# A change to a kernel

A Trainium2 kernel in raw Bass. Each change is traced through the code before it is run; then its result is given, and at the end why.

## The inputs

From the reference program:

~~~python
kernel_name = 'mk_decoder_postln_d1_seqx_r4_8a495b'
~~~

The reference program's inputs, by name, type and shape:

~~~text
x: float32 [4, 512, 256]
ctx_1024: float32 [4, 1601, 256]
L0_attn_in_proj_w: float32 [768, 256]
L0_attn_in_proj_b: float32 [768]
L0_attn_out_proj_w: float32 [256, 512]
L0_attn_out_proj_b: float32 [256]
L0_attn_dyn_w: float32 [240, 256]
L0_attn_dyn_b: float32 [240]
L0_xattn_w_q: float32 [256, 1024]
L0_xattn_w_kv: float32 [256, 2048]
L0_xattn_w_out: float32 [1024, 256]
L0_xattn_b_out: float32 [256]
L0_ffn_Wg: float32 [256, 8]
L0_ffn_W1: float32 [8, 256, 512]
L0_ffn_b1: float32 [8, 512]
L0_ffn_W2: float32 [8, 512, 256]
L0_ffn_b2: float32 [8, 256]
~~~

## The kernel

This version passes the check below. Parts that the changes do not touch are left out, as marked.

~~~python
from contextlib import ExitStack
import concourse.bass as bass
from concourse import mybir
P = 128
F32 = mybir.dt.float32
F32R = mybir.dt.float32r
U32 = mybir.dt.uint32
ALU = mybir.AluOpType
ACT = mybir.ActivationFunctionType
AX = mybir.AxisListType
B, N, E = 4, 512, 256
EC = E // P
NC = N // P
M = 1601
SH_, SD = 16, 16
TAPS, PAD_L = 15, 7
XH, XD = 16, 64
PAIRS = XH // 2
QUADS = XH // 4
MT = (M + P - 1) // P
M_LAST = M - (MT - 1) * P
CW = 402
KC0 = [0, CW, 2 * CW, M - CW]
NE, HID, TOPK = 8, 512, 2
HC = HID // P
QKV = 3 * E
DYN = SH_ * TAPS
ALLW = QKV + DYN
HALF = ALLW // 2
EPS = 1e-5
def sems(ctx, nc, names):
    return {n: ctx.enter_context(nc.semaphore(n)) for n in names.split()}
# ... lines 33 to 60 stand in the diff
        tap = sb("tap", [P, B, SH_, TAPS])
        tmx = sb("tmx", [P, B, SH_])
        tden = sb("tden", [P, B, SH_])
        cprod = sb("cprod", [P, B, E])
        csum = sb("csum", [P, 2, E])
        cat = sb("cat", [P, B, 2 * E])
        cat_hi = sb("cat_hi", [P, 2, 2 * E], F32R)
        cat_lo = sb("cat_lo", [P, 2, 2 * E], F32R)
# ... lines 69 to 75 left out
        ps_qkv = ctx.enter_context(nc.psum_tensor("ps_qkv", [P, 2, 512], F32))
        ps_cat = ctx.enter_context(nc.psum_tensor("ps_cat", [P, 512], F32))
        ps_q = ctx.enter_context(nc.psum_tensor("ps_q", [P, B, E], F32))
        ps_w = ctx.enter_context(nc.psum_tensor("ps_w", [P, 512], F32))
        wgt = ps_w[:, 0:B * B * SH_].rearrange("p (t i h) -> p t i h", t=B, i=B)
        mx, den = (ps_w[:, (B + j) * B * SH_:(B + j + 1) * B * SH_].rearrange("p (t h) -> p t h", t=B) for j in range(2))
        ps_out = ctx.enter_context(nc.psum_tensor("ps_out", [P, 512], F32))
        ps_x1 = ctx.enter_context(nc.psum_tensor("ps_x1", [P, 512], F32))
# ... lines 84 to 90 stand in the diff
        def run(steps, order):
            for c in range(NC + 2):
                for name in order.split():
                    step, d = steps[name[0]]
                    if (0 if d < 1 else 1) <= c + d < NC:
                        if len(name) > 1:
                            step(c + d, int(name[1:]))
                        else:
                            step(c + d)
        @block.sync
        def _(sp):
# ... lines 102 to 105 left out
            for c in range(NC):
# ... lines 107 to 111 left out
                if c == 0:
                    sp.dma_start(bias[:, 0:QKV], a["b_in"].broadcast_to([P, QKV])).then_inc(s["b_in"], 16)
                    sp.dma_start(bias[:, QKV:ALLW], a["b_dyn"].broadcast_to([P, DYN])).then_inc(s["b_in"], 16)
                    sp.dma_start(X[:], a["x"].rearrange("(t p) e -> p t e", p=P)).then_inc(s["res_in"], 16)
# ... lines 116 to 118 left out
            for n in range(NC * B):
                c, t = n // B, n % B
                sp.wait_ge(s["x1_hi_done"], n + 1)
                sp.dma_start(x1_hi[t][:, :, c * P:(c + 1) * P], x1s_hi[:, n % 2].bitcast(F32)).then_inc(x1_out[n % 2], 16)
                sp.wait_ge(s["x1_lo_done"], n + 1)
                sp.dma_start(x1_lo[t][:, :, c * P:(c + 1) * P], x1s_lo[:, n % 2].bitcast(F32)).then_inc(x1_out[n % 2], 16)
            for q in x1_out:
                sp.wait_ge(q, 16 * NC * B)
        @block.gpsimd
        def _(pool):
            pool.memset(ones[:], 1.0)
            pool.memset(neghalf[:], -0.5)
            pool.memset(ident[:], 0.0).then_inc(s["pstep"], 1)
            pool.wait_ge(s["pstep"], 1)
            nc.gpsimd.affine_select(out=ident[:], in_=ident[:], compare_op=ALU.not_equal, fill=1.0, base=0,
                                    pattern=[[-1, P]], channel_multiplier=1).then_inc(s["const_ready"], 1)
            def split_x(c):
                pool.wait_ge(s["x_hi_done"], c + 1)
                nc.gpsimd.tensor_tensor(xT_lo[:, c % 2], xT[:, c % 2], xT_hi[:, c % 2].bitcast(F32),
                                        ALU.subtract).then_inc(s["x_lo_done"], 1)
# ... lines 139 to 154 left out
            def deviation(c):
# ... lines 156 to 159 left out
                nc.gpsimd.tensor_scalar(shift[:], mv[:, :, 0], -1.0, None, ALU.mult).then_inc(s["shift_half"], 1)
                pool.wait_ge(s["rstd_done"], c + 1)
                pool.wait_ge(s["shift_half"], c + 1)
                nc.gpsimd.tensor_tensor(shift[:], shift[:], rstd[:], ALU.mult).then_inc(s["shift_done"], 1)
            split_x(0)
            split_x(1)
            for c in range(NC):
                logits = qkv[:, c % 2, :, QKV:ALLW].rearrange("p t (h k) -> p t h k", k=TAPS)
                pool.wait_ge(s["tap_max"], c + 1)
                for t in range(B):
                    ins = nc.gpsimd.tensor_tensor(tap[:, t], logits[:, t],
                                                  tmx[:, t].unsqueeze(2).broadcast_to([P, SH_, TAPS]), ALU.subtract)
                ins.then_inc(s["tap_sub"], 1)
                pool.wait_ge(s["tap_inv"], c + 1)
                for t in range(B):
                    ins = nc.gpsimd.tensor_tensor(tap[:, t], tap[:, t],
                                                  tden[:, t].unsqueeze(2).broadcast_to([P, SH_, TAPS]), ALU.mult)
                ins.then_inc(s["tap_w"], 1)
                pool.wait_ge(s["tap_w"], c + 1)
                for t in range(B):
                    conv(c, t)
                    if t == 1 and c + 2 < NC:
# ... lines 182 to 187 stand in the diff
            pe.wait_ge(s["fold_in"], 48)
            for kc in range(EC):
                for ec in range(EC):
                    ins = nc.tensor.matmul(ps_qkv[:, kc, 0:DYN], wv_nat[:, ec, kc * P:(kc + 1) * P], dynT[:, ec],
                                           start=ec == 0, stop=ec == EC - 1)
            ins.then_inc(s["fold_mm"], 1)
            pe.wait_ge(s["step"], 3)
            for ec in range(EC):
# ... lines 196 to 198 left out
            def project(c, t):
# ... lines 200 to 202 left out
                for h in range(2):
# ... lines 204 to 206 left out
                    else:
                        pe.wait_ge(s["qkv_ready"], 2 * (n - 1) + h + 1)
# ... lines 209 to 219 left out
                    nc.tensor.matmul(ps_qkv[:, h, 0:HALF], sel[:], bias2[:, h * HALF:(h + 1) * HALF],
                                     start=False, stop=True).then_inc(s["qkv_mm"], 1)
            def turn_cat(c, t):
# ... lines 223 to 233 left out
            def project_out(c, t):
# ... lines 235 to 239 left out
                need(pe, s["y_ready"], n)
                for q, (cc, ww) in enumerate(((cat_hi, wo_hi), (cat_lo, wo_hi), (cat_hi, wo_lo))):
                    for j in range(2 * EC):
                        ins = nc.tensor.matmul(ps_out[:, 0:E], cc[:, n % 2, j * P:(j + 1) * P], ww[:, j],
                                               start=q == 0 and j == 0, stop=False)
                nc.tensor.matmul(ps_out[:, 0:E], sel[:], bo2[:], start=False, stop=True).then_inc(s["out_mm"], 1)
            def turn_x1(c, t):
                n = B * c + t
                pe.wait_ge(s["x1_done"], n + 1)
                need(pe, s["x1_lo_done"], n)
                for k in range(EC):
# ... lines 251 to 260 stand in the diff
                act.wait_ge(x_in[c % 2], 16 * EC * (c // 2 + 1))
                if c >= 2:
                    act.wait_ge(s["qkv_mm"], 2 * B * (c - 1))
                nc.scalar.copy(xT_hi[:, c % 2], xT[:, c % 2]).then_inc(s["x_hi_done"], 1)
            def exp_taps(c):
                act.wait_ge(s["tap_sub"], c + 1)
                nc.scalar.activation(tap[:], tap[:], ACT.Exp).then_inc(s["tap_exp"], 1)
# ... lines 268 to 270 left out
            def high_cat(c, t):
                n = B * c + t
                act.wait_ge(s["cat_tr"], n + 1)
                need(act, s["out_mm"], n - 1)
                nc.scalar.copy(cat_hi[:, n % 2], ps_cat[:]).then_inc(s["cat_hi_done"], 1)
            def high_x1(c, t):
                n = B * c + t
                act.wait_ge(s["x1_tr"], n + 1)
                if n >= 2:
                    act.wait_ge(x1_out[n % 2], 32 * (n // 2))
                nc.scalar.copy(x1s_hi[:, n % 2], ps_x1[:, 0:E].rearrange("p (k n) -> p k n", k=EC))\
                    .then_inc(s["x1_hi_done"], 1)
            def take(c, t):
# ... lines 284 to 287 left out
                for h in range(2):
                    act.wait_ge(s["qkv_mm"], 2 * n + h + 1)
                    nc.scalar.copy(qkv[:, c % 2, t, h * HALF:(h + 1) * HALF], ps_qkv[:, h, 0:HALF])\
                        .then_inc(s["qkv_ready"], 1)
            def give_queries(c):
                act.wait_ge(s["qkv_ready"], 2 * B * (c + 1))
                need(act, s["q_used"], c)
                nc.scalar.copy(ps_q[:], qkv[:, c % 2, :, 0:E]).then_inc(s["q_ready"], 1)
            def normalise(c):
                act.wait_ge(s["shift_done"], c + 1)
# ... lines 298 to 303 stand in the diff
            act.wait_ge(s["fold_evac"], 1)
            nc.scalar.copy(w_hi[:, :, QKV:ALLW], w_raw[:, :, QKV:ALLW]).then_inc(s["w_hi_done"], 1)
            act.wait_ge(s["step"], 2)
            nc.scalar.copy(sel[:], sel_raw[:])
            act.wait_ge(s["fold_evac"], 2)
            nc.scalar.copy(bias2[:], bias[:]).then_inc(s["bias_hi"], 1)
            for t in range(B):
                take(0, t)
            give_queries(0)
            split_x(1)
            act.wait_ge(s["wo_in"], 16)
            nc.scalar.copy(wo_hi[:], wo_raw[:]).then_inc(s["w_hi_done"], 1)
# ... lines 316 to 323 stand in the diff
            def link(ins):
                done[0] += 1
                ins.then_inc(s["step"], 1)
                dve.wait_ge(s["step"], done[0])
            link(nc.vector.memset(sel_raw[:], 0.0))
            nc.vector.memset(sel_raw[0:1], 1.0)
            link(nc.vector.memset(sel_raw[32:33], 1.0))
# ... lines 331 to 336 left out
            nc.vector.tensor_copy(w_raw[:, :, QKV:ALLW], ps_qkv[:, :, 0:DYN]).then_inc(s["fold_evac"], 1)
# ... lines 338 to 341 left out
            for part, cols in enumerate((slice(0, QKV), slice(QKV, ALLW))):
                dve.wait_ge(s["w_hi_done"], part + 1)
                nc.vector.tensor_tensor(w_lo[:, :, cols], w_raw[:, :, cols], w_hi[:, :, cols].bitcast(F32),
                                        ALU.subtract).then_inc(s["w_lo_done"], 1)
# ... lines 346 to 358 left out
            def tap_maxima(c):
                dve.wait_ge(s["qkv_ready"], 2 * B * (c + 1))
                logits = qkv[:, c % 2, :, QKV:ALLW].rearrange("p t (h k) -> p t h k", k=TAPS)
                nc.vector.tensor_reduce(tmx[:], logits, AX.X, ALU.max).then_inc(s["tap_max"], 1)
            def attend(c, part):
                k, v = (qkv[:, c % 2, :, j * E:(j + 1) * E] for j in (1, 2))
                if part == 0:
                    need(dve, s["attn_done"], c)
                    dve.wait_ge(s["q_ready"], c + 1)
# ... lines 368 to 370 left out
                    ins.then_inc(s["q_used"], 1)
                    dve.wait_ge(s["q_used"], c + 1)
                elif part == 1:
# ... lines 374 to 376 left out
                    nc.vector.tensor_tensor(sc[:], sc[:], mx.unsqueeze(2).broadcast_to([P, B, B, SH_]),
                                            ALU.subtract).then_inc(s["score_sub"], 1)
# ... lines 379 to 401 left out
            def low_cat(c, t):
                n = B * c + t
                dve.wait_ge(s["cat_hi_done"], n + 1)
                nc.vector.tensor_tensor(cat_lo[:, n % 2], ps_cat[:], cat_hi[:, n % 2].bitcast(F32),
                                        ALU.subtract).then_inc(s["cat_lo_done"], 1)
            def residual(c, t):
# ... lines 408 to 410 left out
                elif t == 0:
                    dve.wait_ge(s["x1_done"], n)
                dve.wait_ge(s["out_mm"], n + 1)
                nc.vector.tensor_tensor(y[:, t], ps_out[:, 0:E], X[:, t * NC + c], ALU.add).then_inc(s["y_ready"], 1)
                dve.wait_ge(s["y_ready"], n + 1)
# ... lines 416 to 418 left out
            def statistics(c):
                for t in range(B):
                    ins = nc.vector.bn_aggr(mv[:, t], st[:, t])
                ins.then_inc(s["var_ready"], 1)
            def low_x1(c, t):
                n = B * c + t
                dve.wait_ge(s["x1_hi_done"], n + 1)
                if n >= 2:
# ... lines 427 to 441 stand in the diff
    return [[("MX", p, c, h, q) for h in range(2)] for c in range(4) for q in range(NC)]
# ... lines 443 to 457 stand in the diff
    def some(k):
        for _ in range(k):
            if maxima:
                steps.extend(maxima.pop(0))
    for t in range(MT):
        some(MX_BEFORE[t])
        steps.append(("S", p, t))
        some(MX_BEHIND[t])
        before, behind = more.get(t, ((), ()))
        steps.extend(before)
        if t % 2 == 1 and t >= 3:
            steps += [("PV", p, t - 3), ("PV", p, t - 2)]
        steps.extend(behind)
# ... lines 471 to 480 left out
        for t, (before, behind) in part.items():
# ... lines 482 to 484 left out
def one_round(first=False, batch_ends=False, last=False):
    own = {1: ([], [("K", 1, 2), ("K", 1, 3)])}
    loads = {0: ([], ([] if last else [("LDB",)]) + [("LDA",)]), 10: ([], [("WA",)])}
    if batch_ends:
        loads = join(loads, {0: ([], [("LDC",)]), 2: ([], [("X1",)]), 5: ([], [("CX", 0)]), 8: ([], [("CX", 1)])})
    tail = [("SH", 1)] + ([] if last else first_keys(0))
    steps = block(0, join(own, loads, {} if first else chain(1, 1)), maxima_of(1), tail)
# ... lines 492 to 499 left out
class Count:
    def __init__(self, before, steps, prev):
        self.before, self.here, self.prev, self.jobs, self.njobs = before, {}, prev, {}, 0
        self.prologue = not prev
        self.total = {}
        for st in steps:
            for k in self.keys(st, None):
                self.total[k] = self.total.get(k, 0) + 1
# ... lines 508 to 517 left out
    def start(self):
        self.njobs = 0
    def of(self, key):
        return self.before.get(key, 0) + self.here.get(key, 0)
    def slot(self):
        return self.njobs % RING
    def job(self, st):
        if st in self.jobs:
            slot, n = self.jobs[st]
            return slot, self.before.get("ring%d" % slot, 0) + n
        slot, n = self.prev[st]
        return slot, self.before.get("ring%d" % slot, 0) + n
# ... lines 530 to 536 left out
def walk(eng, handle):
    def run(i, steps, before, prev):
        n = Count(before, steps, prev)
        n.start()
        for st in steps:
            handle(i, n, st)
            n.take(st)
        return n
# ... lines 545 to 557 left out
    with eng.Fori(0, QUADS - 2) as j:
        run(QUADS * (B - 1) + 1 + j, inner, before(3 * (B - 1) + j, B - 1), left)
    run(QUADS * B - 1, one_round(last=True), before(3 * B - 1, B - 1), left)
WA_W = EC * (P + P + 2 * P) + 2 * E
WB_W = EC * 2 * P
class FirstLoads:
    def __init__(self, nc, ctx):
        self.ctx_raw, self.wa_raw, self.wb_raw = (
            ctx.enter_context(nc.sbuf_tensor(n, shape, F32))
            for n, shape in (("ctx_raw", [P, EC, M]), ("wa_raw", [P, WA_W]), ("wb_raw", [P, WB_W])))
        self.xbo = ctx.enter_context(nc.sbuf_tensor("xbo", [P, E], F32))
        self.sems = sems(ctx, nc, "ctx_in wa_in wb_in xbo_in")
    def start(self, sp, a):
        sp.dma_start(self.ctx_raw[:], a["ctxT"][0].rearrange("(k p) m -> p k m", p=P))\
            .then_inc(self.sems["ctx_in"], 16)
# ... lines 573 to 578 stand in the diff
    def __init__(self, nc, ctx):
        def sb(name, shape):
            return ctx.enter_context(nc.sbuf_tensor("ex_" + name, shape, F32, side="right"))
        self.raw = [sb(f"raw{u}", [P, WW]) for u in range(STG)]
        self.b1c, self.wg, self.b2_raw = sb("b1c", [P, NE, HC]), sb("wg", [P, EC, NE]), sb("b2_raw", [NE, E])
        self.sems = sems(ctx, nc, "raw_in0 raw_in1 small_in")
        self.raw_in = [self.sems[f"raw_in{u}"] for u in range(STG)]
    def load(self, sp, a, e):
        sp.dma_start(self.raw[e % STG][:], a["pack_e"][e][:, 0:WW]).then_inc(self.raw_in[e % STG], 16)
    def start(self, sp, a):
        sp.dma_start(self.wg[:], a["Wg"].rearrange("(k p) e -> p k e", p=P)).then_inc(self.sems["small_in"], 16)
        sp.dma_start(self.b2_raw[:], a["b2"]).then_inc(self.sems["small_in"], 16)
        sp.dma_start(self.b1c[:], a["pack_e"][:, :, WW:].rearrange("e p c -> p e c")).then_inc(self.sems["small_in"], 16)
        for e in range(STG):
            self.load(sp, a, e)
def cross_attention(nc, a, X, consts, loads, ahead, x1_hi, x1_lo):
    ctx_raw, wa_raw, wb_raw = loads.ctx_raw, loads.wa_raw, loads.wb_raw
    ident, ones = consts["ident"], consts["ones"]
# ... lines 597 to 609 stand in the diff
        row_one = sb("row_one", [P, P], F32R)
        v = sb("v", [P, MT, 4 * XD])
        pexp = sb("pexp", [P, NPB, 2, N])
        total = [sb(f"total{p}", [P, 2, N]) for p in range(2)]
        parts = sb("parts", [P, 2, NC, 4])
        negmax = sb("negmax", [P, NC, P])
        pv_sb, sums, inv, att = (sb(x, [P, N]) for x in ("pv_sb", "sums", "inv", "att"))
        att_hi, att_lo = sb("att_hi", [P, N], F32R), sb("att_lo", [P, N], F32R)
        ps_s = ctx.enter_context(nc.psum_tensor("ps_s", [P, 2, 2, N], F32))
        ps_pv = ctx.enter_context(nc.psum_tensor("ps_pv", [P, N], F32))
        ps_ring = ctx.enter_context(nc.psum_tensor("ps_ring", [P, RING, 512], F32))
        s = sems(ctx, nc, "ones_set zero_set scores_ready exp_done pv_done add_done pv_copied att_ready "
                          "k_hi_done q_hi_done shift_ready x1_in ctx_hi_done ctx_lo_done "
                          "wa_hi_done wa_lo_done wb_hi_done wb_lo_done att_done att_hi_done bias_added filled0 filled1 filled2 "
                          "drained0 drained1 drained2 inv_ready")
        s.update(loads.sems)
        filled = [s[f"filled{r}"] for r in range(RING)]
        drained = [s[f"drained{r}"] for r in range(RING)]
# ... lines 628 to 651 left out
        def _(sp):
            def handle(i, n, st):
# ... lines 654 to 656 left out
                if kind == "LDC":
                    need(sp, s["ctx_lo_done"], n.of("CX"))
                    sp.dma_start(ctx_raw[:], a["ctxT"][bass.ds(next_batch(i), 1)]
                                 .rearrange("b (k p) m -> p (b k) m", p=P)).then_inc(s["ctx_in"], 16)
                elif kind == "LDA":
                    need(sp, s["wa_lo_done"], n.of("WA"))
                    sp.dma_start(wa_raw[:], a["pack_a"][bass.ds(pack_at(i), 1)].rearrange("b p w -> p (b w)"))\
                        .then_inc(s["wa_in"], 16)
                elif kind == "LDB":
                    need(sp, s["wb_lo_done"], n.of("WB"))
                    sp.dma_start(wb_raw[:], a["pack_b"][bass.ds(pack_at(i), 1)].rearrange("b p w -> p (b w)"))\
                        .then_inc(s["wb_in"], 16)
                elif kind == "X1":
                    if not n.prologue:
                        slot, c = n.job(("K", 1, 3))
                        sp.wait_ge(filled[slot], c)
# ... lines 673 to 679 stand in the diff
            def take_bank(n):
                r = n.slot()
                need(pe, drained[r], n.of("ring%d" % r))
                return r
            def project(out, terms):
                for q, (w, x) in enumerate(terms):
                    ins = nc.tensor.matmul(out, w, x, start=q == 0, stop=q == len(terms) - 1)
                return ins
            def handle(i, n, st):
                kind = st[0]
                if kind == "S":
                    p, t = st[1:]
                    if t == 0:
                        r, c = n.job(("SH", p))
                        pe.wait_ge(drained[r], c)
# ... lines 695 to 702 left out
                elif kind == "PV":
                    p, t = st[1:]
                    if t == 0:
                        need(pe, s["pv_copied"], n.of("COPY"))
                        if p == 0:
                            r, c = n.job(("V", MT - 1))
                            pe.wait_ge(drained[r], c)
                    pe.wait_ge(s["exp_done"], n.of("PV") + 1)
                    m, buf = rows(t), pexp_buffer(t)
                    for h in range(2):
                        at = (2 * p + h) * XD
                        ins = nc.tensor.matmul(ps_pv[half(h), :], v[0:m, t, at:at + XD], pexp[0:m, buf, h, :],
                                               start=t == 0, stop=t == MT - 1)
                    ins.then_inc(s["pv_done"], 1)
                elif kind == "K":
                    p, c = st[1:]
# ... lines 719 to 728 stand in the diff
                    project(ps_ring[:, r, 0:CW], terms).then_inc(filled[r], 1)
                elif kind == "Q":
                    p = st[1]
                    r = take_bank(n)
                    pe.wait_ge(s["x1_in"], 32 * n.of("X1"))
                    terms = [(w_kq(wh, p, 1, k), (xh if ch else xl)[:, k, :])
                             for wh, ch in ((1, 1), (0, 1), (1, 0)) for k in range(EC)]
                    project(ps_ring[:, r, :], terms).then_inc(filled[r], 1)
# ... lines 737 to 744 stand in the diff
                    nc.tensor.matmul(ps_ring[:, r, 0:CW], q_hi[p][half(h), q * P:(q + 1) * P],
                                     k_hi[p][half(h), KC0[c]:KC0[c] + CW], start=True, stop=True)\
                        .then_inc(filled[r], 1)
                elif kind == "SH":
                    r = take_bank(n)
                    pe.wait_ge(s["shift_ready"], 2 * (n.of("SH") + 1))
                    for q in range(NC):
                        ins = nc.tensor.matmul(ps_ring[:, r, q * P:(q + 1) * P], negmax[:, q, :], ident[:],
                                               start=True, stop=True)
                    ins.then_inc(filled[r], 1)
                elif kind == "V":
# ... lines 756 to 758 left out
                    terms = [((ctx_hi if ch else ctx_lo)[:, k, ms], w_a(wa_hi if wh else wa_lo, 2, k))
                             for wh, ch in ((1, 1), (0, 1), (1, 0)) for k in range(EC)]
                    project(ps_ring[0:m, r, 0:4 * XD], terms).then_inc(filled[r], 1)
# ... lines 762 to 769 left out
                elif kind == "OP":
# ... lines 771 to 773 left out
                    for q in range(2):
                        cs = slice((2 * j + q) * P, (2 * j + q + 1) * P)
                        terms = [(att_hi[:, cs], w_out(wa_hi, p)), (att_lo[:, cs], w_out(wa_hi, p)),
# ... lines 777 to 784 left out
        def _(act):
            def handle(i, n, st):
                kind = st[0]
                if kind == "S":
                    p, t = st[1:]
                    act.wait_ge(s["scores_ready"], n.of("S") + 1)
                    m, buf, prev = rows(t), pexp_buffer(t), user_before(p, t)
                    first = n.before.get("S", 0)
# ... lines 793 to 796 left out
                elif kind == "PV" and st[2] == MT - 1:
                    act.wait_ge(s["pv_done"], n.of("PV") + 1)
                    need(act, s["att_done"], n.of("R2"))
                    nc.scalar.copy(pv_sb[:], ps_pv[:]).then_inc(s["pv_copied"], 1)
                elif kind == "K":
# ... lines 802 to 804 left out
                    skip = 3 * CW - KC0[3] if c == 3 else 0
                    nc.scalar.copy(k_hi[p][:, KC0[c] + skip:KC0[c] + CW], ps_ring[:, r, skip:CW])\
                        .then_inc(s["k_hi_done"], 1)
                elif kind == "Q":
# ... lines 809 to 811 left out
                    nc.scalar.copy(q_hi[p][:], ps_ring[:, r, :]).then_inc(s["q_hi_done"], 1)
                elif kind == "RS":
# ... lines 814 to 816 left out
                    nc.scalar.copy(sums[:], ps_ring[:, r, :]).then_inc(drained[r], 1)
                elif kind == "R3":
                    act.wait_ge(s["att_done"], n.of("R3") + 1)
                    nc.scalar.copy(att_hi[:], att[:]).then_inc(s["att_hi_done"], 1)
                elif kind == "SH":
# ... lines 822 to 824 left out
                    nc.scalar.copy(q_neg[p][:], ps_ring[:, r, :]).then_inc(drained[r], 1)
                elif kind == "V":
# ... lines 827 to 829 left out
                    nc.scalar.copy(v[0:rows(t), t, :], ps_ring[0:rows(t), r, 0:4 * XD]).then_inc(drained[r], 1)
                elif kind == "CX":
                    k = st[1]
                    act.wait_ge(s["ctx_in"], 16 * n.of("LDC"))
# ... lines 834 to 836 left out
                    nc.scalar.copy(ctx_hi[:, k], ctx_raw[:, k]).then_inc(s["ctx_hi_done"], 1)
                elif kind == "WA":
                    act.wait_ge(s["wa_in"], 16 * n.of("LDA"))
                    nc.scalar.copy(wa_hi[:], wa_raw[:]).then_inc(s["wa_hi_done"], 1)
                elif kind == "WB":
                    act.wait_ge(s["wb_in"], 16 * n.of("LDB"))
                    nc.scalar.copy(wb_hi[:], wb_raw[:]).then_inc(s["wb_hi_done"], 1)
            walk(act, handle)
        def add(eng, engine, n, st):
# ... lines 846 to 849 left out
            first = pexp[0:m, b0] if t == 1 else total[p][0:m]
            engine.tensor_tensor(total[p][0:m], first, pexp[0:m, buf], ALU.add).then_inc(s["add_done"], 1)
# ... lines 852 to 854 left out
        def _(pool):
            def handle(i, n, st):
# ... lines 857 to 866 left out
                elif kind == "CX" and st[1] == 0:
                    k = st[1]
                    pool.wait_ge(s["ctx_hi_done"], n.of("CX") + 1)
                    nc.gpsimd.tensor_tensor(ctx_lo[:, k], ctx_raw[:, k], ctx_hi[:, k].bitcast(F32), ALU.subtract)\
                        .then_inc(s["ctx_lo_done"], 1)
                elif kind == "WA":
                    pool.wait_ge(s["wa_hi_done"], n.of("WA") + 1)
                    nc.gpsimd.tensor_tensor(wa_lo[:], wa_raw[:], wa_hi[:].bitcast(F32), ALU.subtract)\
                        .then_inc(s["wa_lo_done"], 1)
                elif kind == "WB":
                    pool.wait_ge(s["wb_hi_done"], n.of("WB") + 1)
                    nc.gpsimd.tensor_tensor(wb_lo[:], wb_raw[:], wb_hi[:].bitcast(F32), ALU.subtract)\
                        .then_inc(s["wb_lo_done"], 1)
            walk(pool, handle)
        @block.vector
        def _(dve):
# ... lines 883 to 889 left out
            def handle(i, n, st):
# ... lines 891 to 893 left out
                elif kind == "CX" and st[1] == 1:
                    dve.wait_ge(s["ctx_hi_done"], n.of("CX") + 1)
                    nc.vector.tensor_tensor(ctx_lo[:, 1], ctx_raw[:, 1], ctx_hi[:, 1].bitcast(F32), ALU.subtract)\
                        .then_inc(s["ctx_lo_done"], 1)
                elif kind == "K":
                    p, c = st[1:]
                    r = n.slot()
                    skip = 3 * CW - KC0[3] if c == 3 else 0
                    cols = slice(KC0[c] + skip, KC0[c] + CW)
                    dve.wait_ge(s["k_hi_done"], n.of("K") + 1)
                    nc.vector.tensor_tensor(k_lo[p][:, cols], ps_ring[:, r, skip:CW],
                                            k_hi[p][:, cols].bitcast(F32), ALU.subtract).then_inc(drained[r], 1)
                elif kind == "Q":
                    p = st[1]
                    r = n.slot()
                    dve.wait_ge(s["q_hi_done"], n.of("Q") + 1)
                    nc.vector.tensor_tensor(q_lo[p][:], ps_ring[:, r, :], q_hi[p][:].bitcast(F32), ALU.subtract)\
                        .then_inc(drained[r], 1)
                elif kind == "MX":
# ... lines 913 to 915 left out
                    nc.vector.tensor_reduce(parts[:, h, q, c:c + 1], ps_ring[:, r, 0:CW], AX.X, ALU.max)\
                        .then_inc(drained[r], 1)
                elif kind == "SH":
                    p = st[1]
                    r, c = n.job(("MX", p, 3, 1, NC - 1))
                    dve.wait_ge(drained[r], c)
# ... lines 922 to 924 left out
                elif kind == "R1":
                    if st[2] == 0:
                        r, c = n.job(("RS", st[1]))
                        dve.wait_ge(drained[r], c)
# ... lines 929 to 931 left out
                elif kind == "R2":
                    dve.wait_ge(s["inv_ready"], n.of("R1"))
                    dve.wait_ge(s["pv_copied"], n.of("R2") + 1)
# ... lines 935 to 940 left out
                elif kind == "OP":
# ... lines 942 to 947 left out
                    nc.vector.tensor_tensor(xs, ps_ring[:, r, :], xs, ALU.add).then_inc(drained[r], 1)
# ... lines 949 to 952 left out
def experts(nc, a, X, consts, ahead, out):
    ident, ones, neghalf = consts["ident"], consts["ones"], consts["neghalf"]
    T = B * NC
# ... lines 956 to 958 left out
    with ExitStack() as ctx:
        def sb(name, shape, dt=F32):
            return ctx.enter_context(nc.sbuf_tensor("ex_" + name, shape, dt))
        w_hi = sb("w_hi", [P, NE, WW], F32R)
        w_lo = sb("w_lo", [P, NE, WW], F32R)
# ... lines 964 to 979 left out
        run = sb("run", [P, NE, T])
# ... lines 981 to 985 left out
        place = sb("place", [P, T, NE])
# ... lines 987 to 1000 left out
        sel = sb("sel", [P, 2, P], F32R)
# ... lines 1002 to 1012 left out
        s = sems(ctx, nc, "w_hi_done lo_pool lo_dve var_ready rstd_half rstd_ready shift_half shift_ready x_done x2_out xT_tr "
# ... lines 1014 to 1033 left out
        def _(sp):
            for b in range(B):
                sp.wait_ge(s["x_done"], NC * (b + 1))
# ... lines 1037 to 1043 left out
            for b in range(B):
                for j in range(TOPK):
                    src = ybuf[j * B * N + b * N:j * B * N + (b + 1) * N].rearrange("(t p) e -> p t e", p=P)
                    sp.dma_start(back[:, j * T + NC * b:j * T + NC * (b + 1), :], src).then_inc(back_in[b], 16)
            for b in range(B):
                sp.wait_ge(s["fdone"], NC * (b + 1))
                sp.dma_start(out[b].rearrange("(t p) e -> p t e", p=P), X[:, tiles(b), :]).then_inc(s["stored"], 16)
            sp.wait_ge(s["stored"], 16 * B)
        @block.gpsimd
        def _(pool):
# ... lines 1054 to 1064 left out
            for b in range(B):
# ... lines 1066 to 1071 left out
                nc.gpsimd.tensor_scalar(shift[:, tiles(b)], mv[:, tiles(b), 0], -1.0, None, ALU.mult)\
                    .then_inc(s["shift_half"], 1)
                pool.wait_ge(s["rstd_ready"], b + 1)
                pool.wait_ge(s["shift_half"], b + 1)
# ... lines 1076 to 1105 left out
            def add_first(b):
                for t in range(NC * b, NC * (b + 1)):
                    pool.wait_ge(s["first_scaled"], t + 1)
                    nc.gpsimd.tensor_tensor(X[:, t], X[:, t], back[:, t], ALU.add).then_inc(s["first_added"], 1)
# ... lines 1110 to 1126 left out
        def _(pe):
            pe.wait_ge(ahead.sems["small_in"], 48)
# ... lines 1129 to 1167 left out
            def first_layer(q):
# ... lines 1169 to 1174 left out
                terms = [(x, w, k) for x, w in ((xb_hi, w_hi), (xb_lo, w_hi), (xb_hi, w_lo)) for k in range(EC)]
# ... lines 1176 to 1188 left out
            def second_layer(q):
# ... lines 1190 to 1193 left out
                terms = [(h, w, c) for h, w in ((h_hi, w_hi), (h_hi, w_lo), (h_lo, w_hi)) for c in range(HC)]
# ... lines 1195 to 1212 left out
        def _(act):
            act.wait_ge(s["zero_set"], 1)
            nc.scalar.copy(bx[:], zero[:, 0:1].broadcast_to([P, HID + E]))
            def take_weights(e):
                act.wait_ge(raw_in[e % STG], 16 * (e // STG + 1))
                nc.scalar.copy(w_hi[:, e], w_raw[e % STG][:]).then_inc(s["w_hi_done"], 1)
            def normalise(b, ready, sem):
# ... lines 1220 to 1223 left out
            def take_turned(b):
                for t in range(NC * b, NC * (b + 1)):
                    act.wait_ge(s["xT_tr"], t + 1)
                    need(act, s["gate_mm"], t - 1)
                    nc.scalar.copy(xT_f[:, t % 2].rearrange("p k n -> p (k n)"), ps_x[:, t % 2, 0:E]).then_inc(s["xT_act"], 1)
# ... lines 1229 to 1241 left out
            act.wait_ge(ahead.sems["small_in"], 48)
            nc.scalar.copy(bx[0:NE, HID:HID + E], b2_raw[:]).then_inc(s["b_hi_done"], 1)
            act.wait_ge(s["b1_tr"], 1)
            nc.scalar.copy(bx[0:NE, 0:HID], ps_y[0:NE, 1, :]).then_inc(s["b_hi_done"], 1)
            def take_x(q):
                act.wait_ge(s["xb_tr"], q + 1)
                need(act, s["h_mm"], q - 1)
                nc.scalar.copy(xb_hi[:, q % 2], ps_x[:, q % 2, 0:E]).then_inc(s["xb_hi_done"], 1)
                need(act, s["y_mm"], q - 1)
                nc.scalar.copy(sel[:, q % 2], pick[:, q:q + 1].bitcast(F32).broadcast_to([P, P])).then_inc(s["sel_done"], 1)
            def take_h(q):
                act.wait_ge(s["h_mm"], q + 1)
                need(act, s["h_tr"], q - 1)
                nc.scalar.copy(h_f[:, q % 2], ps_h[:, q % 2]).then_inc(s["h_copied"], 1)
# ... lines 1256 to 1279 left out
        def _(dve):
            done = [0]
            def link(ins):
                done[0] += 1
                ins.then_inc(s["step"], 1)
                dve.wait_ge(s["step"], done[0])
            nc.vector.memset(zero[:], 0.0).then_inc(s["zero_set"], 1)
            def statistics(t0, sem):
# ... lines 1288 to 1308 left out
            nc.vector.tensor_tensor(probs[:], logits, over_experts(gred[:]), ALU.subtract).then_inc(s["gate_sub"], 1)
# ... lines 1310 to 1388 left out
            nc.vector.tensor_tensor(bx[LO:LO + NE, 0:HID], ps_y[0:NE, 1, :], bx[0:NE, 0:HID].bitcast(F32),
                                    ALU.subtract).then_inc(s["b_ready"], 1)
            nc.vector.tensor_tensor(bx[LO:LO + NE, HID:HID + E], b2_raw[:], bx[0:NE, HID:HID + E].bitcast(F32),
                                    ALU.subtract).then_inc(s["b_ready"], 1)
# ... lines 1393 to 1418 left out
            for b in range(B):
                for t in range(NC * b, NC * (b + 1)):
                    dve.wait_ge(s["first_added"], t + 1)
                    ins = nc.vector.scalar_tensor_tensor(out=X[:, t], in0=back[:, T + t], scalar=norm[:, t, 1:2], in1=X[:, t],
                                                         op0=ALU.mult, op1=ALU.add)
                link(ins)
                statistics(NC * b, s["fvar"])
def build(nc, a, out):
    with ExitStack() as ctx:
        X = ctx.enter_context(nc.sbuf_tensor("X", [P, B * NC, E], F32))
        consts = {n: ctx.enter_context(nc.sbuf_tensor(n, [P, P], F32)) for n in ("ident", "ones", "neghalf")}
        x1_hi = nc.dram_tensor("x1_hi", [B, P, EC, N], F32, kind="Internal").ap()
# ... lines 1431 to 1437 stand in the diff
def layout(i):
    import numpy as np
    f = {k: np.asarray(v) for k, v in i.items()}
    q, k = f["L0_xattn_w_q"], f["L0_xattn_w_kv"][:, :XH * XD]
    v, o = f["L0_xattn_w_kv"][:, XH * XD:], f["L0_xattn_w_out"]
    def cols(w, quad, pair=None):
        lo = quad * 4 * XD if pair is None else (quad * 2 + pair) * 2 * XD
        w = w[:, lo:lo + (4 if pair is None else 2) * XD]
        return w.reshape(EC, P, -1).transpose(1, 0, 2).reshape(P, -1)
# ... lines 1447 to 1449 left out
    pack_a = np.stack([np.concatenate([cols(k, n, 0), cols(q, n, 0), cols(v, n), rows(j, 0), rows(j, 1)], 1)
                       for j, n in enumerate(nxt)])
    pack_b = np.stack([np.concatenate([cols(k, n, 1), cols(q, n, 1)], 1) for n in nxt])
# ... lines 1453 to 1480 left out
~~~

## The check

Each version is built for the chip and then run in the instruction-level simulator with its race detector on. The run must end, and the outputs must be finite and agree with the reference within bounds. A version can fail by a data race, a semaphore race, a deadlock, NaN or inf, wrong values, a read of memory that it has not written, or a refusal by the build. The simulator fills memory that was never written with NaN and refuses most reads of bytes that still belong to an earlier tile. The race detector takes semaphore waits and drains, with what follows from them, as order. Queue order serves between TensorE's matmuls and transposes, except in the row-tile case below; on another engine it does not order a compute instruction's write after an earlier compute instruction's read, whatever the distance. It also counts as data races, when nothing orders them, two engines on one PSUM bank and 32-partition quadrant, reads included; two matmuls from different row tiles of one tiling mode into one bank and quadrant; and two Pool instructions in which different Q7 cores both read or both write the same 16 partitions, the cores being counted from each operand's start partition. A wait on an engine's compute instruction covers its earlier compute instructions. Most reads of SBUF or PSUM bytes last written under another tensor's name are refused, padding included.

## Change 1, to the kernel above

~~~diff
--- before.py
+++ after.py
@@ -33,28 +33,30 @@
 def need(eng, sem, value):
     if not isinstance(value, int) or value > 0:
         eng.wait_ge(sem, value)
-def self_attention(nc, a, X, consts, loads, x1_hi, x1_lo):
+def self_attention(nc, a, X, consts, loads, first, x1_hi, x1_lo):
     ident, ones, neghalf = consts["ident"], consts["ones"], consts["neghalf"]
     with ExitStack() as ctx:
         def sb(name, shape, dt=F32):
             return ctx.enter_context(nc.sbuf_tensor("sa_" + name, shape, dt))
         w_raw = sb("w_raw", [P, EC, ALLW])
-        w_hi = sb("w_hi", [P, EC, ALLW], F32R)
-        w_lo = sb("w_lo", [P, EC, ALLW], F32R)
         wv_nat = sb("wv_nat", [P, EC, E])
         dynT = sb("dynT", [P, EC, DYN])
         bv_col = sb("bv_col", [P, EC])
         bv_wide = sb("bv_wide", [P, EC, P])
         bias = sb("bias", [P, ALLW])
         wo_raw = sb("wo_raw", [P, 2 * EC, E])
-        wo_hi = sb("wo_hi", [P, 2 * EC, E], F32R)
-        wo_lo = sb("wo_lo", [P, 2 * EC, E], F32R)
         bo = sb("bo", [P, E])
-        sel_raw, sel = sb("sel_raw", [P, P]), sb("sel", [P, P], F32R)
-        bias2, bo2 = sb("bias2", [P, ALLW], F32R), sb("bo2", [P, E], F32R)
+        sel_raw = sb("sel_raw", [P, P])
         xT = sb("xT", [P, 2, EC, B, P])
         xT_hi = sb("xT_hi", [P, 2, EC, B, P], F32R)
         xT_lo = sb("xT_lo", [P, 2, EC, B, P], F32R)
+        w_hi = sb("w_hi", [P, EC, ALLW], F32R)
+        w_lo = sb("w_lo", [P, EC, ALLW], F32R)
+        bias2 = sb("bias2", [P, ALLW], F32R)
+        wo_hi = sb("wo_hi", [P, 2 * EC, E], F32R)
+        wo_lo = sb("wo_lo", [P, 2 * EC, E], F32R)
+        sel = sb("sel", [P, P], F32R)
+        bo2 = sb("bo2", [P, E], F32R)
         qkv = sb("qkv", [P, 2, B, ALLW])
         prod = sb("prod", [P, B, B * E])
         sc = sb("sc", [P, B, B, SH_])
@@ -84,7 +86,8 @@
         s = sems(ctx, nc, "fold_in w_in b_in wo_in res_in x_in0 x_in1 const_ready fold_mm fold_evac w_hi_done w_lo_done x_hi_done x_lo_done "
                           "qkv_mm qkv_ready score_sub score_exp tap_max tap_sub tap_exp tap_inv tap_w conv_step "
                           "conv_done attn_done cat_tr cat_hi_done cat_lo_done out_mm var_ready rstd_half rstd_done bias_hi bias_ready bo_ready "
-                          "q_ready q_used shift_half shift_done x1_done y_ready x1_tr x1_hi_done x1_lo_done x1_out0 x1_out1 step pstep")
+                          "q_ready q_used shift_half shift_done x1_done y_ready x1_tr x1_hi_done x1_lo_done x1_out0 x1_out1 step pstep "
+                          "first_hi first_lo key_mm key_hi key_lo")
         x_in = [s["x_in0"], s["x_in1"]]
         x1_out = [s["x1_out0"], s["x1_out1"]]
         block = ctx.enter_context(nc.Block())
@@ -182,6 +185,12 @@
                         split_x(c + 2)
                 if c >= 1:
                     deviation(c - 1)
+            for n, (lo, raw, hi) in enumerate(((first.wa_lo[:], loads.wa_raw[:], first.wa_hi[:]),
+                                               (first.ctx_lo[:, 0], loads.ctx_raw[:, 0], first.ctx_hi[:, 0]),
+                                               (first.ctx_lo[:, 1], loads.ctx_raw[:, 1], first.ctx_hi[:, 1]),
+                                               (first.wb_lo[:], loads.wb_raw[:], first.wb_hi[:]))):
+                pool.wait_ge(s["first_hi"], n + 1)
+                nc.gpsimd.tensor_tensor(lo, raw, hi.bitcast(F32), ALU.subtract).then_inc(s["first_lo"], 1)
             deviation(NC - 1)
         @block.tensor
         def _(pe):
@@ -251,10 +260,24 @@
                     ins = nc.tensor.transpose(ps_x1[:, k * P:(k + 1) * P], X[:, t * NC + c, k * P:(k + 1) * P],
                                               ident[:])
                 ins.then_inc(s["x1_tr"], 1)
-            steps = dict(P=(project, 1), C=(turn_cat, -1), O=(project_out, -1), X=(turn_x1, -2))
+            def first_key(c, j):
+                if c < NC - 1:
+                    return
+                pe.wait_ge(s["first_lo"], 3)
+                pe.wait_ge(s["qkv_ready"], 2 * NC * B)
+                need(pe, s["key_lo"], j - 1)
+                cols = slice(KC0[j], KC0[j] + CW)
+                terms = [(w, x, k) for w, x in ((first.wa_hi, first.ctx_hi), (first.wa_lo, first.ctx_hi),
+                                                (first.wa_hi, first.ctx_lo)) for k in range(EC)]
+                for q, (w, x, k) in enumerate(terms):
+                    ins = nc.tensor.matmul(ps_qkv[:, j % 2, 0:CW], w[:, k * P:(k + 1) * P], x[:, k, cols],
+                                           start=q == 0, stop=q == len(terms) - 1)
+                ins.then_inc(s["key_mm"], 1)
+            steps = dict(P=(project, 1), C=(turn_cat, -1), O=(project_out, -1), X=(turn_x1, -2), K=(first_key, -1),
+                         L=(first_key, -2))
             for t in range(B):
                 project(0, t)
-            run(steps, "C0 X0 C1 P0 X1 O0 C2 O1 P1 X2 C3 P2 O2 X3 P3 O3")
+            run(steps, "C0 X0 C1 P0 X1 O0 C2 O1 P1 L2 X2 C3 P2 O2 L3 X3 P3 O3 K0 K1")
         @block.scalar
         def _(act):
             def split_x(c):
@@ -298,6 +321,21 @@
                 for t in range(B):
                     nc.scalar.activation(X[:, t * NC + c], y[:, t], ACT.Identity, bias=shift[:, t:t + 1], scale=rstd[:, t:t + 1])\
                         .then_inc(s["x1_done"], 1)
+            firsts = ((first.wa_hi[:], loads.wa_raw[:], "wa_in"), (first.ctx_hi[:, 0], loads.ctx_raw[:, 0], "ctx_in"),
+                      (first.ctx_hi[:, 1], loads.ctx_raw[:, 1], "ctx_in"), (first.wb_hi[:], loads.wb_raw[:], "wb_in"))
+            def split_first(c, j):
+                if c < NC - 1:
+                    return
+                hi, raw, arrived = firsts[j]
+                act.wait_ge(s["qkv_mm"], 2 * NC * B)
+                act.wait_ge(loads.sems[arrived], 16)
+                nc.scalar.copy(hi, raw).then_inc(s["first_hi"], 1)
+            def high_key(c, j):
+                if c < NC - 1:
+                    return
+                skip = 3 * CW - KC0[3] if j == 3 else 0
+                act.wait_ge(s["key_mm"], j + 1)
+                nc.scalar.copy(first.k_hi[:, KC0[j] + skip:KC0[j] + CW], ps_qkv[:, j % 2, skip:CW]).then_inc(s["key_hi"], 1)
             act.wait_ge(s["w_in"], 16)
             nc.scalar.copy(w_hi[:, :, 0:QKV], w_raw[:, :, 0:QKV]).then_inc(s["w_hi_done"], 1)
             split_x(0)
@@ -316,8 +354,8 @@
             act.wait_ge(s["res_in"], 32)
             nc.scalar.copy(bo2[:], bo[:]).then_inc(s["bias_hi"], 1)
             steps = dict(P=(take, 1), C=(high_cat, -1), X=(high_x1, -2), T=(exp_taps, 0), E=(exp_scores, 0), S=(split_x, 2),
-                         Q=(give_queries, 1), N=(normalise, -1))
-            run(steps, "C0 X0 C1 T P0 E X1 C2 P1 X2 C3 S P2 X3 P3 Q N")
+                         Q=(give_queries, 1), N=(normalise, -1), D=(split_first, 0), K=(high_key, -1), L=(high_key, -2))
+            run(steps, "C0 X0 L1 C1 T P0 E X1 L2 C2 P1 D0 X2 L3 C3 S P2 D1 X3 P3 D2 Q K0 N D3")
         @block.vector
         def _(dve):
             done = [0]
@@ -427,15 +465,24 @@
                     dve.wait_ge(x1_out[n % 2], 32 * (n // 2))
                 nc.vector.tensor_tensor(x1s_lo[:, n % 2], ps_x1[:, 0:E].rearrange("p (k n) -> p k n", k=EC),
                                         x1s_hi[:, n % 2].bitcast(F32), ALU.subtract).then_inc(s["x1_lo_done"], 1)
+            def low_key(c, j):
+                if c < NC - 1:
+                    return
+                skip = 3 * CW - KC0[3] if j == 3 else 0
+                cols = slice(KC0[j] + skip, KC0[j] + CW)
+                dve.wait_ge(s["key_hi"], j + 1)
+                nc.vector.tensor_tensor(first.k_lo[:, cols], ps_qkv[:, j % 2, skip:CW], first.k_hi[:, cols].bitcast(F32),
+                                        ALU.subtract).then_inc(s["key_lo"], 1)
             steps = dict(W=(split_out, 0), A=(attend, 0), M=(tap_maxima, 1), C=(low_cat, -1), R=(residual, -1),
-                         V=(statistics, -1), X=(low_x1, -2))
+                         V=(statistics, -1), X=(low_x1, -2), K=(low_key, -1), L=(low_key, -2))
             tap_maxima(0)
-            run(steps, "A0 X0 C0 C1 A2 A1 X1 R0 C2 A3 W X2 R1 C3 X3 R2 A4 R3 V A5 M")
+            run(steps, "A0 X0 L1 C0 C1 A2 A1 X1 L2 R0 C2 A3 W X2 L3 R1 C3 X3 R2 A4 R3 V A5 M K0")
 RING = 3
 RING_JOBS = ("K", "Q", "MX", "SH", "V", "RS", "OP")
 NPB = 7
 MX_BEFORE = (0, 0, 1, 0, 0, 0, 0, 0, 0, 0, 1, 0, 1)
 MX_BEHIND = (1, 1, 1, 1, 1, 1, 1, 1, 1, 1, 1, 1, 1)
+VALUES_FIRST = 5
 def pexp_buffer(t):
     return NPB - 1 if t == MT - 1 else t % (NPB - 1)
 def maxima_of(p):
@@ -443,15 +490,12 @@
 def first_keys(p):
     return [("K", p, 0), ("Q", p), ("K", p, 1)]
 def first_round():
-    steps = [("LDC",), ("LDA",), ("LDB",), ("X1",), ("WA",), ("CX", 0), ("CX", 1), ("WB",)] + first_keys(0)
-    steps += [("K", 0, 2), ("K", 0, 3)]
+    steps = [("LDC",), ("LDA",), ("LDB",), ("X1",)] + [("V", t) for t in range(VALUES_FIRST)] + [("Q", 0)]
     todo = maxima_of(0)
-    for t in range(MT):
-        for _ in range(2 if t < len(todo) - MT else 1):
-            steps += todo.pop(0)
-        steps.append(("V", t))
-    for group in todo:
+    for n, group in enumerate(todo):
         steps += group
+        if n % 2 == 1 and VALUES_FIRST + n // 2 < MT:
+            steps.append(("V", VALUES_FIRST + n // 2))
     return steps + [("SH", 0)] + first_keys(1)
 def block(p, more, maxima, tail):
     steps = []
@@ -573,6 +617,14 @@
         sp.dma_start(self.xbo[:], a["b_xo"].broadcast_to([P, E])).then_inc(self.sems["xbo_in"], 16)
         sp.dma_start(self.wa_raw[:], a["pack_a"][QUADS - 1]).then_inc(self.sems["wa_in"], 16)
         sp.dma_start(self.wb_raw[:], a["pack_b"][QUADS - 1]).then_inc(self.sems["wb_in"], 16)
+class FirstOperands:
+    def __init__(self, nc, ctx, prefix):
+        def sb(name, shape):
+            return ctx.enter_context(nc.sbuf_tensor(prefix + name, shape, F32R))
+        self.ctx_hi, self.ctx_lo = sb("ctx_hi", [P, EC, M]), sb("ctx_lo", [P, EC, M])
+        self.wa_hi, self.wa_lo = sb("wa_hi", [P, WA_W]), sb("wa_lo", [P, WA_W])
+        self.wb_hi, self.wb_lo = sb("wb_hi", [P, WB_W]), sb("wb_lo", [P, WB_W])
+        self.k_hi, self.k_lo = sb("k_hi0", [P, M]), sb("k_lo0", [P, M])
 STG = 2
 WW = EC * HID + HC * E
 class Ahead:
@@ -597,13 +649,10 @@
     with ExitStack() as ctx:
         def sb(name, shape, dt=F32):
             return ctx.enter_context(nc.sbuf_tensor("xa_" + name, shape, dt))
-        ctx_hi = sb("ctx_hi", [P, EC, M], F32R)
-        ctx_lo = sb("ctx_lo", [P, EC, M], F32R)
-        wa_hi, wa_lo = sb("wa_hi", [P, WA_W], F32R), sb("wa_lo", [P, WA_W], F32R)
-        wb_hi, wb_lo = sb("wb_hi", [P, WB_W], F32R), sb("wb_lo", [P, WB_W], F32R)
+        first = FirstOperands(nc, ctx, "xa_")
+        ctx_hi, ctx_lo, wa_hi, wa_lo, wb_hi, wb_lo = first.ctx_hi, first.ctx_lo, first.wa_hi, first.wa_lo, first.wb_hi, first.wb_lo
         xh, xl = sb("xh", [P, EC, N], F32R), sb("xl", [P, EC, N], F32R)
-        k_hi = [sb(f"k_hi{p}", [P, M], F32R) for p in range(2)]
-        k_lo = [sb(f"k_lo{p}", [P, M], F32R) for p in range(2)]
+        k_hi, k_lo = [first.k_hi, sb("k_hi1", [P, M], F32R)], [first.k_lo, sb("k_lo1", [P, M], F32R)]
         q_hi = [sb(f"q_hi{p}", [P, N], F32R) for p in range(2)]
         q_lo = [sb(f"q_lo{p}", [P, N], F32R) for p in range(2)]
         q_neg = [sb(f"q_neg{p}", [P, N], F32R) for p in range(2)]
@@ -673,7 +722,8 @@
                     for dst, src in ((xh, x1_hi), (xl, x1_lo)):
                         sp.dma_start(dst[:].bitcast(F32), src[bass.ds(next_batch(i), 1)]
                                      .rearrange("b p k n -> p (b k) n")).then_inc(s["x1_in"], 16)
-            ahead.start(sp, a)
+                    if n.prologue:
+                        ahead.start(sp, a)
             walk(sp, handle)
         @block.tensor
         def _(pe):
@@ -719,10 +769,10 @@
                     r = take_bank(n)
                     if c == 0:
                         if p == 0:
-                            pe.wait_ge(s["ctx_lo_done"], n.of("CX"))
-                            pe.wait_ge(s["wa_lo_done"], n.of("WA"))
+                            need(pe, s["ctx_lo_done"], n.of("CX"))
+                            need(pe, s["wa_lo_done"], n.of("WA"))
                         else:
-                            pe.wait_ge(s["wb_lo_done"], n.of("WB"))
+                            need(pe, s["wb_lo_done"], n.of("WB"))
                     cols = slice(KC0[c], KC0[c] + CW)
                     terms = [(w_kq(wh, p, 0, k), (ctx_hi if ch else ctx_lo)[:, k, cols])
                              for wh, ch in ((1, 1), (0, 1), (1, 0)) for k in range(EC)]
@@ -737,8 +787,9 @@
                 elif kind == "MX":
                     p, c, h, q = st[1:]
                     r = take_bank(n)
-                    kr, kc = n.job(("K", p, c))
-                    pe.wait_ge(drained[kr], kc)
+                    if not n.prologue:
+                        kr, kc = n.job(("K", p, c))
+                        pe.wait_ge(drained[kr], kc)
                     if c == 0:
                         qr, qc = n.job(("Q", p))
                         pe.wait_ge(drained[qr], qc)
@@ -1431,7 +1482,9 @@
         x1_lo = nc.dram_tensor("x1_lo", [B, P, EC, N], F32, kind="Internal").ap()
         with ExitStack() as early:
             loads = FirstLoads(nc, early)
-            self_attention(nc, a, X, consts, loads, x1_hi, x1_lo)
+            with ExitStack() as place:
+                first = FirstOperands(nc, place, "first_")
+            self_attention(nc, a, X, consts, loads, first, x1_hi, x1_lo)
             ahead = Ahead(nc, ctx)
             cross_attention(nc, a, X, consts, loads, ahead, x1_hi, x1_lo)
         experts(nc, a, X, consts, ahead, out)
~~~

### Trace

1. The hunks, in order.
- Hunk 1: `self_attention` takes `first`; the F32R tensors `w_hi`, `w_lo`, `bias2`, `wo_hi`, `wo_lo`, `sel`, `bo2` move behind `xT_lo`. SBUF addresses change, sizes do not.
- Hunk 2: new semaphores `first_hi first_lo key_mm key_hi key_lo`.
- Hunk 3: Pool writes `first.wa_lo`, `first.ctx_lo`, `first.wb_lo` before the last `deviation`.
- Hunk 4: PE `first_key` writes `ps_qkv[:, j % 2, 0:CW]` from `first.wa_*`, `first.ctx_*`.
- Hunks 5, 6: ACT `split_first` writes the `first.*_hi` tensors; `high_key` writes `first.k_hi`; new order.
- Hunk 7: DVE `low_key` writes `first.k_lo`; new order; `VALUES_FIRST = 5`.
- Hunk 8: `first_round` drops `WA`, `CX`, `WB` and the four `("K", 0, c)`; `V` and `MX` are reordered.
- Hunk 9: class `FirstOperands`, names built as `prefix + name`.
- Hunk 10: `cross_attention` allocates `FirstOperands(nc, ctx, "xa_")`.
- Hunk 11: `ahead.start` moves behind the prologue's `X1` loads.
- Hunks 12, 13: `wait_ge` becomes `need`; the prologue's `MX` skips the wait on `K`.
- Hunk 14: `build` allocates `FirstOperands(nc, place, "first_")` in a scope that closes before `self_attention`.

2. Which arguments do the new steps get? `run` calls a step when `(0 if d < 1 else 1) <= c + d < NC`, and the new bodies act only for argument 3. `D` (d = 0) acts at c = 3, `K` (d = -1) at c = 4, `L` (d = -2) at c = 5.
- PE: keys 0, 1 at c = 4, keys 2, 3 at c = 5.
- ACT: D0 to D3 at c = 3, key 0 at c = 4, keys 1, 2, 3 at c = 5. DVE handles the keys likewise.
- `first_hi`, `first_lo`, `key_mm`, `key_hi` and `key_lo` each reach 4 in index order, so every wait value is attainable.

3. Where do the `first_` tensors lie? Per partition: ctx 2 × 2 × 1601 × 4 = 25616 bytes; `WA_W` = 1024 + 512 = 1536, so wa takes 12288; wb 4096; k 12808. Total 54808. The scope closes, and the `sa_` tensors are allocated next. If allocation restarts at the same base, the `sa_` offsets are:
- `w_raw` 0 to 8064 (ALLW = 1008), `wv_nat` to 10112, `dynT` to 12032, `bv_col` 8 bytes, `bv_wide` to about 13064
- `bias` to about 17096, `wo_raw` to about 21192, `bo` to about 22216, `sel_raw` to about 22728
- `xT` to about 30920, `xT_hi` to 39112, `xT_lo` to 47304, `w_hi` to 55368

The 54808 bytes end inside `w_hi`. `bias2`, `wo_hi`, `sel` and `bo2`, still read at c = 4, stay outside. The reorder in hunk 1 fits this overlap exactly.

4. Are the overwrites ordered after the last `sa_` accesses? `split_first` waits `qkv_mm >= 2 * NC * B` = 32, the last projection, which reads `xT_hi`, `xT_lo` and `w_hi`.
- `ctx_hi` (0 to 12808) covers the fold operands and `w_raw`, whose consumers feed the projections.
- `ctx_lo` (12808 to 25616) covers the end of `bv_wide`, `bias`, `wo_raw`, `bo`, `sel_raw` and the start of `xT`. Pool writes it after `first_hi >= 2`, which follows ACT's earlier copies and `qkv_mm` 32. The DVE read of `wo_raw` in `split_out` is in lines left out; its order against this write is not settled here.
- `wa_hi` (25616 to 31760) covers `xT`, last read by Pool's `split_x(3)`, whose output `xT_lo` feeds the projections of chunk 3; their waits are left out.
- `k_hi0`, `k_lo0` are written behind `key_mm`, itself behind `first_lo >= 3`.

The printed lines give no race here.

5. Can the new waits form a cycle? ACT at c = 3 runs D0 after `C2`; the `P` steps are idle (argument 4). `qkv_mm` 32 comes from PE's `P3` at c = 2, which waits `qkv_ready` 29 and 30 from ACT's c = 2 pass. That is earlier. Pool's new block follows conv(3, 3) and waits `first_hi` 4, given by D3 after `N` = normalise(2), which needs `shift_done` 3 from `deviation(2)`, issued just before the block. PE key 0 at the end of c = 4 needs `first_lo` 3 and `qkv_ready` 32, the latter from ACT's c = 2 pass. ACT at c = 4 runs K0 before `N`; `key_mm` 1 does not depend on `shift_done` 4, so nothing loops. At c = 5, PE `L2` needs `key_lo` 1, from DVE's `K0` at c = 4. `L3` needs `key_lo` 2, from DVE's `L1` after `X0`, which needs `x1_hi_done` from PE's earlier `X0`. All waits can be met.

6. PSUM banks. `ps_qkv` is two banks of 512 fp32 and CW = 402 fits. Key 0 waits `qkv_ready >= 32`, ACT's last read of both banks. Key 2 reuses bank 0 after `key_lo >= 1`, key 3 bank 1 after `key_lo >= 2`. ACT reads after `key_mm`, DVE after `key_hi`. While DVE reads key j, ACT can only read key j + 1 in the other bank, since key j + 2 needs `key_lo` j + 1. The bank rule on the PSUM page of the Trainium skill, one engine at a time per bank and quadrant, holds. `start=q == 0` opens each group. `low_key` has one PSUM input.

7. Reads within `self_attention`. PE reads `first.wa_hi`, `wa_lo`, `ctx_hi`, `ctx_lo` under the `first_` names that ACT and Pool wrote; `first_lo >= 3` covers wa and both ctx halves. For j = 3, skip = 1206 − 1199 = 7, so columns 1206 to 1601 complete the range. Names and bytes agree.

8. Who writes `xa_ctx_hi` before its first read? In `cross_attention` the tensors are new: `sb("ctx_hi", ...)` with prefix `"xa_"`. The prologue is now `LDC, LDA, LDB, X1, V0 … V4, Q0`. The writers `nc.scalar.copy(ctx_hi[:, k], ctx_raw[:, k])` and `nc.scalar.copy(wa_hi[:], wa_raw[:])` run only on `CX` and `WA` steps, both removed from `first_round`. The step `("V", 0)` builds `terms` from `(ctx_hi if ch else ctx_lo)[:, k, ms]` and `w_a(wa_hi if wh else wa_lo, 2, k)`. Those are `xa_ctx_hi` and `xa_wa_hi`, not written under those names before this read. If the addresses coincide, the bytes were last written as `first_ctx_hi` and `first_wa_hi`, and the check refuses most reads of bytes last written under another tensor's name. If they do not coincide, the bytes hold some other tensor's data or nothing. The read is refused on both layouts. `xa_k_hi0` in the prologue's `MX` and `xa_wb_hi` in `("K", 1, 0)` have the same fault later.

9. The remaining places. `n.of("WB")` is 0 in the prologue, where `need` skips the wait. `MX` groups number 16; odd n = 1 to 15 add V5 to V12, so all 13 tiles appear. `ahead.start` still runs once. The `before` totals in `walk` are left out, so the counts after the prologue are not checked. `self_attention` does not grow in SBUF.

10. Weighing. The read in step 8 is certain on every schedule, at the first `V` matmul of `cross_attention`. Before it stand only open points, among them the `wo_raw` order in step 4, and whether the build accepts accesses to tensors whose scope has closed, on which the Trainium skill does not say. The printed lines show neither as a fault. The forecast is a refused read of bytes that belong to another tensor.

Verdict before the run: it reads memory that it has not written, or goes out of bounds (chance of passing: 6 in 100).

### Result

The version read memory that it had not written, or went out of bounds.

~~~text
RuntimeError: Attempt to read data for sbuf tensor xa_ctx_hi (id: 64) accessed memory that's potentially conflicting with
  - first_ctx_hi (line 623, 
~~~

## Trying a fix

Step 8 found this fault: the message's `xa_ctx_hi` (id 64) is the `V` operand, and `first_ctx_hi` (line 623, cut there) names the conflicting bytes. A repair can read through the writer's handles while reserving their range. Living side by side through `self_attention` would likely overfill SBUF. Weights and `k_hi`, `k_lo` are mended alike.

~~~diff
--- before.py
+++ after.py
@@ -644,5 +644,5 @@
         for e in range(STG):
             self.load(sp, a, e)
-def cross_attention(nc, a, X, consts, loads, ahead, x1_hi, x1_lo):
+def cross_attention(nc, a, X, consts, loads, first, ahead, x1_hi, x1_lo):
     ctx_raw, wa_raw, wb_raw = loads.ctx_raw, loads.wa_raw, loads.wb_raw
     ident, ones = consts["ident"], consts["ones"]
@@ -650,5 +650,5 @@
         def sb(name, shape, dt=F32):
             return ctx.enter_context(nc.sbuf_tensor("xa_" + name, shape, dt))
-        first = FirstOperands(nc, ctx, "xa_")
+        FirstOperands(nc, ctx, "xa_")
         ctx_hi, ctx_lo, wa_hi, wa_lo, wb_hi, wb_lo = first.ctx_hi, first.ctx_lo, first.wa_hi, first.wa_lo, first.wb_hi, first.wb_lo
         xh, xl = sb("xh", [P, EC, N], F32R), sb("xl", [P, EC, N], F32R)
@@ -1487,5 +1487,5 @@
             self_attention(nc, a, X, consts, loads, first, x1_hi, x1_lo)
             ahead = Ahead(nc, ctx)
-            cross_attention(nc, a, X, consts, loads, ahead, x1_hi, x1_lo)
+            cross_attention(nc, a, X, consts, loads, first, ahead, x1_hi, x1_lo)
         experts(nc, a, X, consts, ahead, out)
 def layout(i):
~~~

The prologue now reads the eight tensors under the names that wrote them. The unused `xa_` set keeps 54808 bytes from `xh` and later tensors, so the space total is unchanged. The message itself shows that the two ranges overlap, and both follow `FirstLoads` on the left side. The risk is a hidden second fault, in a left-out wait or count on the removed `K`, `CX`, `WA` and `WB` steps; a pass is more likely. Chance of passing: 82 in 100.

The patched version passed the check.

The run confirms that one set of handles removes the refusal; the patched version was not run on a chip. The overlap stays, so the patch changes names and quiets the check, while the program does the same. It gives up nothing of the change, but relies on the unused `xa_` set landing on the `first_` bytes. The forecast's "The prologue now reads the eight tensors" is false: `MX` reads only `k_hi`, and no printed prologue step reads `k_lo` of pair 0. That a side by side layout overfills SBUF can be counted from the printed allocations.

## Why change 1 failed

The deciding rule comes from the check's statement: most reads of bytes last written under another tensor's name are refused. Before the change the `CX`, `WA`, `WB` and `("K", 0, c)` steps of `first_round` wrote the operands under the names that the later steps read.

Likely only the checker objects: both sets have the same order and shapes and each follows `FirstLoads`, so a chip would read the intended values (not run).

The trace in hindsight. Step 8 decided it and holds. The later faults that it names are absent from the patched version, which reads `first.k_hi` and `first.wb_hi`.

Step 5 is false in "`x1_hi_done` from PE's earlier `X0`": PE's `turn_x1` increments `x1_tr`; ACT's `high_x1` increments `x1_hi_done`. Step 3 is false in listing `bias2` among the tensors "still read at c = 4": its printed reads are in `project`, whose last call (argument 3) comes at c = 2; of the four tensors named there, `project_out` reads `wo_hi`, `sel` and `bo2` at c = 4. The byte totals 54808 and 55368 recount correctly.

Step 3 guessed the allocation base; steps 4 and 9 rested on left-out lines (`split_out`, the projection waits, `walk`). The runs settle that the build accepts tensors whose scope has closed, and the message that the two sets overlap. The patched version keeps the layout from which step 3 infers the `wo_raw` overlap, and the checker reports no race there.

To carry over. When producer steps move into an earlier phase and the later phase allocates its own tensors over the same SBUF bytes, check for each first read that the bytes were written under the name the reader uses; equal addresses do not satisfy the check.
